# A change to a kernel

A Trainium2 kernel in raw Bass for eight cores. Each change is traced through the code before it is run; then its result is given, and at the end why.

## The inputs

The reference program's inputs, by name, type and shape, before any split over the cores:

~~~text
dense_ctx: float32 [1024, 16]
ids: int32 [1024, 39]
tbl_0: float32 [1000, 32]
tbl_1: float32 [1250, 32]
tbl_2: float32 [1000, 32]
tbl_3: float32 [1250, 32]
tbl_4: float32 [1000, 32]
tbl_5: float32 [1250, 32]
tbl_6: float32 [12500, 32]
tbl_7: float32 [1000, 32]
tbl_8: float32 [12500, 32]
tbl_9: float32 [12500, 32]
tbl_10: float32 [12500, 32]
tbl_11: float32 [125000, 32]
tbl_12: float32 [1250, 32]
tbl_13: float32 [1000, 32]
tbl_14: float32 [12500, 32]
tbl_15: float32 [125000, 32]
tbl_16: float32 [1250, 32]
tbl_17: float32 [1250, 32]
tbl_18: float32 [125000, 32]
tbl_19: float32 [12500, 32]
tbl_20: float32 [125000, 32]
tbl_21: float32 [125000, 32]
tbl_22: float32 [12500, 32]
tbl_23: float32 [12500, 32]
tbl_24: float32 [1250, 32]
tbl_25: float32 [1000, 32]
tbl_26: float32 [125000, 32]
tbl_27: float32 [12500, 32]
tbl_28: float32 [12500, 32]
tbl_29: float32 [12500, 32]
tbl_30: float32 [1000, 32]
tbl_31: float32 [1250, 32]
tbl_32: float32 [1000, 32]
tbl_33: float32 [1000, 32]
tbl_34: float32 [12500, 32]
tbl_35: float32 [1250, 32]
tbl_36: float32 [12500, 32]
tbl_37: float32 [1250, 32]
tbl_38: float32 [12500, 32]
W_top1: float32 [208, 512]
b_top1: float32 [512]
W_top2: float32 [512, 256]
b_top2: float32 [256]
W_top3: float32 [256, 1]
L0_rec_W1: float32 [1521, 128]
L0_rec_W2: float32 [2496, 128]
~~~

## The kernel

This version passes the check below. Lines that stand in the diff are not repeated here, as marked.

~~~python
from contextlib import ExitStack
import numpy as np
import concourse.bass as bass
from concourse import mybir
# ... lines 5 to 10 stand in the diff
B = B_ALL // CORES
K1, K2 = 128, 128
H = K1 // 2
DENSE = 16
TOP1, TOP2 = 512, 256
P = 128
Q = P // D
R = 4
BLOCK = Q * R
NBLK = B // BLOCK
NB = R * P
A = P // BLOCK
GATHERS = -(-F // A)
FPAD = GATHERS * A
PARTS = 3
PF = PARTS * FPAD
GROUPS = 3
GF = GROUPS * F
SHIFTS = [4, 3]
# ... lines 30 to 70 stand in the diff
            return ctx.enter_context(nc.sbuf_tensor(name, shape, dt))
        def pb(name, shape):
            return ctx.enter_context(nc.psum_tensor(name, shape, F32))
        def sem(name):
            return ctx.enter_context(nc.semaphore(name))
        ids_raw = sb("ids_raw", [P, NBLK + 1, GATHERS], mybir.dt.int32)
        idx = sb("idx", [P, NBLK, GATHERS], mybir.dt.int32)
# ... lines 78 to 135 stand in the diff
        parts_ready = sem("parts_ready")
        xt_in_psum = sem("xt_in_psum")
# ... lines 138 to 146 stand in the diff
        h1_turned = sem("h1_turned")
        h1_ready = sem("h1_ready")
# ... lines 149 to 370 stand in the diff
        def _(pe):
# ... lines 372 to 499 stand in the diff
    nc = bacc.Bacc("TRN2", target_bir_lowering=False, num_devices=1)
    per_core = [{} for _ in range(CORES)]
    def give(name, a, split=False):
        whole = None if split else np.ascontiguousarray(a)
        for core, arrays in enumerate(per_core):
            arrays[name] = np.ascontiguousarray(a[core]) if split else whole
        a = per_core[0][name]
        return nc.dram_tensor(name, a.shape, mybir.dt.from_np(a.dtype), kind="ExternalInput").ap()
    tables = [np.asarray(inputs[f"tbl_{f}"]) for f in range(F)]
    fields = np.minimum(np.arange(FPAD), F - 1)
    ids = np.asarray(inputs["ids"])[:, fields].reshape(CORES, NBLK, Q, R, GATHERS, A)
    ids = ids.transpose(0, 2, 3, 5, 1, 4).reshape(CORES, P, NBLK, GATHERS)
    start = np.concatenate([[0], np.cumsum([len(t) for t in tables])]).astype(np.int32)[fields]
    start = np.tile(start.reshape(GATHERS, A).T, (BLOCK, 1))
    ids = np.concatenate([ids, np.broadcast_to(start[None, :, None], (CORES, P, 1, GATHERS))], axis=2)
    w1 = np.asarray(inputs["L0_rec_W1"]).reshape(F, F, K1)
    forward = np.zeros((GF, CHUNKS, H), w1.dtype)
    mirrored = np.zeros((GF, CHUNKS, H), w1.dtype)
    for p in range(RIGHTS):
        for s in range(SHIFTS[p]):
            i, j = pair_fields(p, s)
            forward[:, chunk(s, p)], mirrored[:, chunk(s, p)] = w1[i, j, 0:H], w1[j, i, 0:H]
    forward[(GROUPS - 1) * F:, chunk(0, RIGHTS - 1)] = 0
    mirrored[(GROUPS - 1) * F:, chunk(0, RIGHTS - 1)] = 0
    w2 = np.asarray(inputs["L0_rec_W2"]).reshape(F, H, K2)
    w2_rows = np.zeros((P, I2, K2), w2.dtype)
    for odd in range(2):
        steps = len(range(odd, F, 2))
        w2_rows[odd * H:(odd + 1) * H, :steps] = w2[odd::2].transpose(1, 0, 2)
    kept = np.zeros((2, P, KEPT_STEPS, K1 - H), w1.dtype)
    for at, n, i in kept_places():
        kept[0, at:at + i + 1, n] = w1[i, :i + 1, H:]
        kept[1, at:at + i, n] = w1[:i, i, H:]
    out = nc.dram_tensor("out", (B, 1), F32, kind="ExternalOutput").ap()
    dlrm_tower(
        nc, give("ids", ids, split=True), give("table", np.concatenate(tables)),
        give("one_hot", one_hot()), give("identity", np.eye(P, dtype=np.float32)),
        give("w1_pairs", forward), give("w1_mirrored", mirrored),
        give("w1_kept", kept[0]), give("w1_kept_mirrored", kept[1]), give("w2", w2_rows),
        give("w_top1", np.asarray(inputs["W_top1"])),
        give("b_top1", np.asarray(inputs["b_top1"]).reshape(M1, P).T),
        give("w_top2", np.asarray(inputs["W_top2"]).reshape(M1, P, TOP2).transpose(1, 0, 2)),
        give("b_top2", np.asarray(inputs["b_top2"]).reshape(M2, P).T),
        give("w_top3", np.asarray(inputs["W_top3"]).reshape(M2, P).T),
        give("dense_t", np.asarray(inputs["dense_ctx"]).reshape(CORES, B, DENSE).transpose(0, 2, 1), split=True), out)
    results = run_bass_kernel_spmd(nc, per_core, core_ids=list(range(CORES))).results
    return np.concatenate([results[core]["out"] for core in range(CORES)], axis=0)
~~~

## The check

Each version is built for the chip and then run in the instruction-level simulator with its race detector on. The run must end, and the outputs must be finite and agree with the reference within bounds. A version can fail by a data race, a semaphore race, a deadlock, NaN or inf, wrong values, a read of memory that it has not written, or a refusal by the build. The simulator fills memory that was never written with NaN and refuses most reads of bytes that still belong to an earlier tile.

## Change 1, to the kernel above

~~~diff
--- before.py
+++ after.py
@@ -5,6 +5,7 @@
 from concourse.alu_op_type import AluOpType as ALU
 F32 = mybir.dt.float32
 BF16 = mybir.dt.bfloat16
+U16 = mybir.dt.uint16
 ACT = mybir.ActivationFunctionType
 CORES = 8
 B_ALL, F, D = 1024, 39, 32
@@ -30,41 +31,43 @@
 RIGHTS = len(SHIFTS)
 LEFTS = max(SHIFTS)
 CHUNKS = sum(SHIFTS)
-SHIFT_ROWS = 120
 HALF = NB // 2
 QF = Q * F
 GRAM = H + F
-DIAGS = 3
 RUNS = 2
 RRUN = R // RUNS
 I2 = -(-F // 2)
-LOW = D
-LOW_STEPS = LOW // 4
-HIGH_STEPS = -(-(F - LOW) // 2)
-KEPT_STEPS = LOW_STEPS + HIGH_STEPS
-KEPT_WAIT = 7
+KEPT_STEPS = I2
 M1, M2 = TOP1 // P, TOP2 // P
-EARLY = 2
 PIECES = [(0, GATHERS - 1), (GATHERS - 1, GATHERS)]
+UNITS = [(0, 1), (2, 3), (4, 5), (6,), (7,)]
+LEFT_BANKS = 3
+PROD_SLOTS = 4
+DIAGS = 4
+LEAD = 3
+ONE = 0x3F80
+def unit_of(n):
+    return next(u for u, blocks in enumerate(UNITS) if n in blocks)
 def partners(s):
     return sum(s < n for n in SHIFTS)
 def chunk(s, p):
     return sum(partners(t) for t in range(s)) + p
+def shift_of(c):
+    return next(s for s in range(LEFTS) if c < chunk(s, partners(s)))
 def pair_fields(p, s):
     g, i = np.divmod(np.arange(GF), F)
     return (i + s) % F, (i + CHUNKS * g + sum(SHIFTS[:p + 1]) - 1) % F
 def kept_places():
-    low = [(LOW * (i % 4), i // 4, i) for i in range(LOW)]
-    high = [(H * ((i - LOW) % 2), LOW_STEPS + (i - LOW) // 2, i) for i in range(LOW, F)]
-    return low + high
+    return [(H * (i % 2), i // 2, i) for i in range(F)]
 def one_hot():
-    out = np.zeros((PF, 1 + RIGHTS, P), np.float32)
-    arrays = [np.arange(P) % F] + [pair_fields(p, 0)[1] for p in range(RIGHTS)]
+    out = np.zeros((P, LEFTS + RIGHTS + 1, P), np.uint16)
+    arrays = [pair_fields(0, s)[0] for s in range(LEFTS)] + [pair_fields(p, 0)[1] for p in range(RIGHTS)]
     for n, field in enumerate(arrays):
         for part in range(PARTS):
-            out[part * FPAD + field, n, np.arange(len(field))] = 1.0
+            out[part * FPAD + field, n, np.arange(GF)] = ONE
+    out[np.arange(P), LEFTS + RIGHTS, np.arange(P)] = ONE
     return out
-def dlrm_tower(nc, ids, table, one_hot_sel, identity, w1_pairs, w1_mirrored, w1_kept, w1_kept_mirrored,
+def dlrm_tower(nc, ids, table, one_hot_bits, identity, w1_pairs, w1_mirrored, w1_kept, w1_kept_mirrored,
                w2, w_top1, b_top1, w_top2, b_top2, w_top3, dense_t, out):
     with ExitStack() as ctx:
         def sb(name, shape, dt=F32):
@@ -78,58 +81,63 @@
         rows = sb("rows", [P, NBLK, GATHERS, D])
         xh = sb("xh", [P, NBLK, R, H + PF])
         xt = sb("xt", [PF, 2, NB], BF16)
-        left = sb("left", [P, 2, LEFTS, NB])
-        prod = sb("prod", [GF, 2, CHUNKS, NB])
-        h1t = sb("h1t", [P, 2, HALF])
+        right = sb("right", [P, 2, RIGHTS, NB])
+        prod = sb("prod", [GF, PROD_SLOTS, CHUNKS, NB])
+        h1t = sb("h1t", [P, 2, NB])
         xdiag = sb("xdiag", [P, DIAGS, R, Q, F])
         gh = sb("gh", [P, I2, NBLK, Q, R])
         gx = sb("gx", [P, KEPT_STEPS, NBLK, Q, R])
-        sel = sb("sel", [PF, 1 + RIGHTS, P], BF16)
+        bits = sb("bits", [P, LEFTS + RIGHTS + 1, P], U16)
         ident = sb("ident", [P, P])
-        ident_b = sb("ident_b", [P, P], BF16)
         w1s = sb("w1s", [GF, CHUNKS, H])
+        w1a = sb("w1a", [GF, CHUNKS, H])
+        w1b = sb("w1b", [GF, CHUNKS, H])
         w2s = sb("w2s", [P, I2, K2])
         w1k = sb("w1k", [P, KEPT_STEPS, K1 - H])
         w1k_a = sb("w1k_a", [P, KEPT_STEPS, K1 - H])
         w1k_b = sb("w1k_b", [P, KEPT_STEPS, K1 - H])
-        wt1a = sb("wt1a", [K2, TOP1])
-        wt1b = sb("wt1b", [H + DENSE, TOP1])
+        wt1_2 = sb("wt1_2", [K2, TOP1])
+        wt1_1 = sb("wt1_1", [P, TOP1])
+        wt1_d = sb("wt1_d", [DENSE, TOP1])
         wt2 = sb("wt2", [P, M1, TOP2])
         wt3 = sb("wt3", [P, M2])
         bt1 = sb("bt1", [P, M1])
         bt2 = sb("bt2", [P, M2])
-        z2 = sb("z2", [K2, B])
-        z1 = sb("z1", [H + DENSE, B])
+        dense = sb("dense", [DENSE, B])
+        z = sb("z", [P, 2, B])
         t1 = sb("t1", [P, M1, B])
         t2 = sb("t2", [P, M2, B])
         y = sb("y", [1, B])
-        sel_raw = sb("sel_raw", [PF, 1 + RIGHTS, P])
-        w1a = sb("w1a", [GF, CHUNKS, H])
-        w1b = sb("w1b", [GF, CHUNKS, H])
-        ps_right = pb("ps_right", [P, 2, RIGHTS, NB])
-        ps_main = pb("ps_main", [P, 2, NB])
-        ps_left = pb("ps_left", [P, NB])
+        ps_left = pb("ps_left", [P, LEFT_BANKS, NB])
+        ps_turn = pb("ps_turn", [P, NB])
+        ps_main = pb("ps_main", [P, NB])
+        ps_h1 = pb("ps_h1", [P, NB])
         ps_gram = pb("ps_gram", [P, NB])
-        ps_xt = ps_left[:].bitcast(BF16)[0:PF, 0:NB]
+        ps_z = pb("ps_z", [P, NB])
+        ps_xt = ps_turn[:].bitcast(BF16)[0:PF, 0:NB]
         high = xh[:].bitcast(BF16)[:, :, :, 2 * H + 1::2]
-        banks = ps_right[:].rearrange("p s r n -> p (s r) n")
-        NBANKS = 2 * RIGHTS
-        gram_banks = [ps_left, ps_gram]
-        def gram_of(k):
-            src = gram_banks[k][:, 0:RRUN * QF].rearrange("j (r q i) -> j i q r", r=RRUN, q=Q)
-            return src, slice(k * RRUN, (k + 1) * RRUN)
+        picks = bits[:].bitcast(BF16)
+        ident_b = picks[:, LEFTS + RIGHTS, :]
+        top1_bank = [ps_left[:, m, 0:B] for m in range(LEFT_BANKS)] + [ps_main[:, 0:B]]
+        top2_bank = [ps_z[:, 0:B], ps_gram[:, 0:B]]
+        def gram_bank(v):
+            return ps_gram if v % 2 == 0 else ps_h1
+        def gram_of(v):
+            src = gram_bank(v)[:, 0:RRUN * QF].rearrange("j (r q i) -> j i q r", r=RRUN, q=Q)
+            n, k = divmod(v, RUNS)
+            return src, n, slice(k * RRUN, (k + 1) * RRUN)
         ids_in = sem("ids_in")
-        consts_in = sem("consts_in")
+        bits_in = sem("bits_in")
+        w1_in = sem("w1_in")
+        ident_in = sem("ident_in")
         weights_in = sem("weights_in")
         idx_ready = sem("idx_ready")
         gathered = [[sem(f"gathered{n}_{piece}") for piece in range(len(PIECES))] for n in range(NBLK)]
         out_done = sem("out_done")
         diag_zeroed = sem("diag_zeroed")
-        sel_ready = sem("sel_ready")
-        ident_ready = sem("ident_ready")
+        gx_zeroed = sem("gx_zeroed")
         w1_added = sem("w1_added")
         w1_ready = sem("w1_ready")
-        gx_zeroed = sem("gx_zeroed")
         w1k_ready = sem("w1k_ready")
         x_turned = sem("x_turned")
         rest_ready = sem("rest_ready")
@@ -138,9 +146,8 @@
         xt_ready = sem("xt_ready")
         diag_ready = sem("diag_ready")
         left_in_psum = sem("left_in_psum")
-        left_ready = sem("left_ready")
-        shifted = [[sem(f"shifted{n}_{s}") for s in range(LEFTS)] for n in range(2)]
         right_in_psum = sem("right_in_psum")
+        right_ready = sem("right_ready")
         prod_ready = sem("prod_ready")
         prod_used = sem("prod_used")
         h1t_ready = sem("h1t_ready")
@@ -149,222 +156,238 @@
         gram_full = sem("gram_full")
         gh_ready = sem("gh_ready")
         gx_ready = sem("gx_ready")
-        bank_full = sem("bank_full")
-        bank_read = sem("bank_read")
+        z_full = sem("z_full")
+        kept_full = sem("kept_full")
+        z2_ready = sem("z2_ready")
+        z1_ready = sem("z1_ready")
+        top_full = sem("top_full")
+        by_act = sem("by_act")
+        by_dve = sem("by_dve")
+        y_ready = sem("y_ready")
         block = ctx.enter_context(nc.Block())
-        order = ([("sum2",), ("kept",)] + [("top1", m) for m in range(M1)] + [("top2", m) for m in range(M2)]
-                 + [("top3", 0)])
-        use = {what: n for n, what in enumerate(order)}
-        bank = {what: banks[:, n % NBANKS] for what, n in use.items()}
-        bank["kept",] = ps_main[:, NBLK % 2]
-        fourth = [slice(n * I2 // 4, (n + 1) * I2 // 4) for n in range(4)]
-        weights = [(w2s[:, fourth[0]], w2[:, fourth[0]]), (bt1[:], b_top1),
-                   (w2s[:, fourth[1]], w2[:, fourth[1]]), (bt2[:], b_top2),
-                   (w2s[:, fourth[2]], w2[:, fourth[2]]), (wt3[:], w_top3),
-                   (w2s[:, fourth[3]], w2[:, fourth[3]]), (z1[H:], dense_t),
-                   (w1k_a[:], w1_kept), (wt1b[0:H], w_top1[0:H]),
-                   (w1k_b[:], w1_kept_mirrored), (wt1b[H:], w_top1[H + K2:]),
-                   (wt1a[:], w_top1[H:H + K2]), (wt2[:], w_top2)]
-        PER_BLOCK = 2
+        weights = [(w2s[:], w2), (w1k_a[:], w1_kept), (w1k_b[:], w1_kept_mirrored),
+                   (wt2[:], w_top2), (wt1_2[:], w_top1[H:H + K2]),
+                   (wt1_1[0:H], w_top1[0:H]), (wt1_1[H:], w_top1[0:H]), (wt1_d[:], w_top1[H + K2:]),
+                   (dense[:], dense_t), (bt1[:], b_top1), (bt2[:], b_top2), (wt3[:], w_top3)]
+        W_ALL = 16 * len(weights)
+        PER_BLOCK = 3
         @block.sync
         def _(sp):
             sp.dma_start(ids_raw[:], ids).then_inc(ids_in, 16)
-            for dst, src in ((ident[:], identity), (sel_raw[:], one_hot_sel), (w1a[:], w1_pairs),
-                             (w1b[:], w1_mirrored)):
-                sp.dma_start(dst, src).then_inc(consts_in, 16)
-            for n in range(NBLK):
-                sp.wait_ge(left_ready, n + 1)
-                if n >= 2:
-                    sp.wait_ge(prod_ready, LEFTS * (n - 1))
-                for s in range(1, LEFTS):
-                    sp.dma_start(left[0:SHIFT_ROWS, n % 2, s], left[s:s + SHIFT_ROWS, n % 2, 0])\
-                      .then_inc(shifted[n % 2][s], 16)
+            sp.dma_start(bits[:], one_hot_bits).then_inc(bits_in, 16)
+            sp.dma_start(w1a[:], w1_pairs).then_inc(w1_in, 16)
+            sp.dma_start(w1b[:], w1_mirrored).then_inc(w1_in, 16)
+            sp.dma_start(ident[:], identity).then_inc(ident_in, 16)
+            for n in range(-(-len(weights) // PER_BLOCK)):
+                sp.wait_ge(prod_ready, LEFTS * (n + 1))
                 for dst, src in weights[PER_BLOCK * n:PER_BLOCK * (n + 1)]:
                     sp.dma_start(dst, src).then_inc(weights_in, 16)
         @block.gpsimd
         def _(pool):
+            def gather(n, g):
+                piece = next(k for k, (first, end) in enumerate(PIECES) if first <= g < end)
+                nc.gpsimd.indirect_dma_start(
+                    rows[:, n, g, :], None, table,
+                    bass.IndirectOffsetOnAxis(ap=idx[:, n, g:g + 1], axis=0)).then_inc(gathered[n][piece], 16)
+            def pace(n, g):
+                p = LEFTS * (n - LEAD)
+                if g == 2:
+                    pool.wait_ge(parts_ready, len(PIECES) * (n - LEAD + 2))
+                else:
+                    pool.wait_ge(prod_ready, p + (g if g > 2 else g + 1))
             pool.wait_ge(idx_ready, 1)
             for n in range(NBLK):
-                for piece, (first, end) in enumerate(PIECES):
-                    for g in range(first, end):
-                        nc.gpsimd.indirect_dma_start(
-                            rows[:, n, g, :], None, table,
-                            bass.IndirectOffsetOnAxis(ap=idx[:, n, g:g + 1], axis=0)).then_inc(gathered[n][piece], 16)
+                for g in range(GATHERS):
+                    if n >= LEAD:
+                        pace(n, g)
+                    gather(n, g)
         @block.vector
         def _(dve):
             dve.wait_ge(ids_in, 16)
             nc.vector.tensor_tensor(idx[:], ids_raw[:, 0:NBLK], ids_raw[:, NBLK:].broadcast_to([P, NBLK, GATHERS]),
                                     ALU.add).then_inc(idx_ready, 1)
+            nc.vector.memset(gx[D:H], 0.0).then_inc(gx_zeroed, 1)
             nc.vector.memset(xdiag[:], 0.0).then_inc(diag_zeroed, 1)
-            nc.vector.memset(gx[D:H, LOW_STEPS:], 0.0).then_inc(gx_zeroed, 1)
-            dve.wait_ge(consts_in, 64)
+            dve.wait_ge(w1_in, 32)
             nc.vector.tensor_tensor(w1s[:], w1a[:], w1b[:], ALU.add).then_inc(w1_added, 1)
             dve.wait_ge(w1_added, 1)
             same = chunk(SHIFTS[0] - 1, 0)
             nc.vector.tensor_copy(w1s[0:F, same, :], w1a[0:F, same, :]).then_inc(w1_ready, 1)
-            def x_part(n, part, piece):
+            def x_part(part, piece):
                 first, end = PIECES[piece]
                 return slice(H + part * FPAD + first * A, H + part * FPAD + end * A)
             def high_half(n, part, piece):
-                at = x_part(n, part, piece)
+                at = x_part(part, piece)
                 return high[:, n, :, at.start - H:at.stop - H]
             def turn(n, piece):
                 first, end = PIECES[piece]
                 dve.wait_ge(gathered[n][piece], 16 * (end - first))
-                nc.vector.transpose(xh[:, n, :, x_part(n, 0, piece)].rearrange("p r (g a) -> p g r a", a=A),
+                nc.vector.transpose(xh[:, n, :, x_part(0, piece)].rearrange("p r (g a) -> p g r a", a=A),
                                     rows[:, n, first:end].rearrange("p g (r a) -> p g r a", a=A)).then_inc(x_turned, 1)
             def split_once(n, piece):
                 dve.wait_ge(x_turned, len(PIECES) * n + piece + 1)
-                nc.vector.tensor_tensor(xh[:, n, :, x_part(n, 1, piece)], xh[:, n, :, x_part(n, 0, piece)],
+                nc.vector.tensor_tensor(xh[:, n, :, x_part(1, piece)], xh[:, n, :, x_part(0, piece)],
                                         high_half(n, 0, piece), ALU.subtract).then_inc(rest_ready, 1)
             def split_twice(n, piece):
                 dve.wait_ge(rest_ready, len(PIECES) * n + piece + 1)
-                nc.vector.tensor_tensor(xh[:, n, :, x_part(n, 2, piece)], xh[:, n, :, x_part(n, 1, piece)],
+                nc.vector.tensor_tensor(xh[:, n, :, x_part(2, piece)], xh[:, n, :, x_part(1, piece)],
                                         high_half(n, 1, piece), ALU.subtract).then_inc(parts_ready, 1)
             def bring(n):
-                pieces = range(len(PIECES))
-                if n == 0:
-                    for piece in pieces:
-                        turn(n, piece)
-                        split_once(n, piece)
-                        split_twice(n, piece)
-                else:
-                    for piece in pieces:
-                        turn(n, piece)
-                    for piece in pieces:
-                        split_once(n, piece)
-                    for piece in pieces:
-                        split_twice(n, piece)
+                for piece in range(len(PIECES)):
+                    turn(n, piece)
+                    split_once(n, piece)
+                    split_twice(n, piece)
             def products(n, s):
+                dve.wait_ge(left_in_psum, LEFTS * n + s + 1)
                 if s == 0:
-                    dve.wait_ge(left_ready, n + 1)
-                    dve.wait_ge(right_in_psum, n + 1)
-                else:
-                    dve.wait_ge(shifted[n % 2][s], 16 * (n // 2 + 1))
-                if n >= 2:
-                    dve.wait_ge(prod_used, LEFTS * (n - 2) + s + 1)
+                    dve.wait_ge(right_ready, RIGHTS * (n + 1))
+                if n >= PROD_SLOTS:
+                    dve.wait_ge(prod_used, LEFTS * unit_of(n - PROD_SLOTS) + s + 1)
                 ps = partners(s)
-                nc.vector.tensor_tensor(prod[:, n % 2, chunk(s, 0):chunk(s, ps), :], ps_right[0:GF, n % 2, 0:ps, :],
-                                        left[0:GF, n % 2, s].unsqueeze(1).broadcast_to([GF, ps, NB]),
-                                        ALU.mult).then_inc(prod_ready, 1)
-            for n in range(-1, NBLK):
-                if 0 <= n:
-                    products(n, 0)
+                left = ps_left[0:GF, (LEFTS * n + s) % LEFT_BANKS]
+                nc.vector.tensor_tensor(prod[:, n % PROD_SLOTS, chunk(s, 0):chunk(s, ps), :],
+                                        left.unsqueeze(1).broadcast_to([GF, ps, NB]),
+                                        right[0:GF, n % 2, 0:ps, :], ALU.mult).then_inc(prod_ready, 1)
+            def move_gram(v):
+                dve.wait_ge(gram_full, v + 1)
+                src, n, r = gram_of(v)
+                for odd in range(2):
+                    steps = len(range(odd, F, 2))
+                    last = nc.vector.tensor_copy(gh[odd * H:(odd + 1) * H, 0:steps, n, :, r], src[0:H, odd::2])
+                last.then_inc(gh_ready, 1)
+                for odd in range(2):
+                    steps = len(range(odd, F, 2))
+                    last = nc.vector.tensor_copy(gx[odd * H:odd * H + F, 0:steps, n, :, r], src[H:GRAM, odd::2])
+                last.then_inc(gx_ready, 1)
+            bring(0)
+            for n in range(NBLK):
+                products(n, 0)
+                products(n, 1)
                 if n + 1 < NBLK:
                     bring(n + 1)
-                if 0 <= n:
-                    for s in range(1, LEFTS):
-                        products(n, s)
-            dve.wait_ge(weights_in, 16 * len(weights))
-            nc.vector.tensor_tensor(w1k[:], w1k_a[:], w1k_b[:], ALU.add).then_inc(w1k_ready, 1)
-            for n, k in [(n, k) for n in (NBLK - 2, NBLK - 1) for k in range(RUNS)]:
-                dve.wait_ge(gram_full, RUNS * n + k + 1)
-                dve.wait_ge(gx_ready, RUNS * n + k)
-                src, r = gram_of(k)
-                for a in range(4):
-                    nc.vector.tensor_copy(gx[a * LOW:(a + 1) * LOW, 0:LOW_STEPS, n, :, r], src[H:H + LOW, a:LOW:4])
-                for odd in range(2):
-                    steps = len(range(LOW + odd, F, 2))
-                    last = nc.vector.tensor_copy(gx[odd * H:odd * H + F, LOW_STEPS:LOW_STEPS + steps, n, :, r],
-                                                 src[H:GRAM, LOW + odd::2])
-                last.then_inc(gx_ready, 1)
+                products(n, 2)
+                products(n, 3)
+                if n == NBLK - 2:
+                    dve.wait_ge(weights_in, W_ALL)
+                    nc.vector.tensor_tensor(w1k[:], w1k_a[:], w1k_b[:], ALU.add).then_inc(w1k_ready, 1)
+            move_gram(RUNS * NBLK - 1)
+            dve.wait_ge(kept_full, 1)
+            nc.vector.tensor_copy(z[:, 1, :], ps_turn[:, 0:B]).then_inc(z1_ready, 1)
+            for full, dst, src, bias in ((2, t1[:, 1], top1_bank[1], bt1[:, 1:2]),
+                                         (4, t1[:, 3], top1_bank[3], bt1[:, 3:4]),
+                                         (6, t2[:, 1], top2_bank[1], bt2[:, 1:2])):
+                dve.wait_ge(top_full, full)
+                nc.vector.tensor_scalar(dst, src, bias, 0.0, op0=ALU.add, op1=ALU.max).then_inc(by_dve, 1)
         @block.scalar
         def _(act):
-            act.wait_ge(consts_in, 64)
-            nc.scalar.copy(ident_b[:], ident[:]).then_inc(ident_ready, 1)
-            nc.scalar.copy(sel[:], sel_raw[:]).then_inc(sel_ready, 1)
             def move_xt(n):
                 act.wait_ge(xt_in_psum, n + 1)
                 if n >= 2:
-                    act.wait_ge(right_in_psum, n - 1)
+                    act.wait_ge(left_in_psum, LEFTS * (n - 1))
                 nc.scalar.copy(xt[:, n % 2], ps_xt).then_inc(xt_ready, 1)
-            def move_left(n):
-                act.wait_ge(left_in_psum, n + 1)
+            def move_right(n, p):
+                act.wait_ge(right_in_psum, RIGHTS * n + p + 1)
                 if n >= 2:
-                    act.wait_ge(prod_ready, LEFTS * (n - 2) + 1)
-                    for s in range(1, LEFTS):
-                        act.wait_ge(shifted[n % 2][s], 16 * (n // 2))
-                nc.scalar.copy(left[:, n % 2, 0], ps_left[:]).then_inc(left_ready, 1)
+                    act.wait_ge(prod_ready, LEFTS * (n - 1))
+                nc.scalar.copy(right[:, n % 2, p], ps_turn[:]).then_inc(right_ready, 1)
+            def move_h1t(u):
+                act.wait_ge(prod_used, LEFTS * (u + 1))
+                if u >= 2:
+                    act.wait_ge(h1_turned, u - 1)
+                cols = slice(0, HALF * len(UNITS[u]))
+                nc.scalar.copy(h1t[:, u % 2, cols], ps_main[:, cols]).then_inc(h1t_ready, 1)
+            def move_h1(u):
+                act.wait_ge(h1_turned, u + 1)
+                first = UNITS[u][0]
+                if len(UNITS[u]) == 2:
+                    dst = xh[:, first:first + 2, :, 0:H]
+                    src = ps_h1[:].rearrange("p (r n k) -> p n r k", r=R, n=2)
+                else:
+                    dst = xh[:, first, :, 0:H].rearrange("p (b r) k -> p r b k", b=2)
+                    src = ps_h1[:, 0:HALF].rearrange("p (r b k) -> p r b k", r=R // 2, b=2)
+                nc.scalar.copy(dst, src).then_inc(h1_ready, 1)
+            def move_gh(v):
+                act.wait_ge(gram_full, v + 1)
+                src, n, r = gram_of(v)
+                for odd in range(2):
+                    steps = len(range(odd, F, 2))
+                    last = nc.scalar.copy(gh[odd * H:(odd + 1) * H, 0:steps, n, :, r], src[0:H, odd::2])
+                last.then_inc(gh_ready, 1)
+            def move_gx(v):
+                if v == 0:
+                    act.wait_ge(gx_zeroed, 1)
+                src, n, r = gram_of(v)
+                for odd in range(2):
+                    steps = len(range(odd, F, 2))
+                    last = nc.scalar.copy(gx[odd * H:odd * H + F, 0:steps, n, :, r], src[H:GRAM, odd::2])
+                last.then_inc(gx_ready, 1)
             def make_diag(n):
+                if n == 0:
+                    act.wait_ge(diag_zeroed, 1)
                 if n >= DIAGS:
                     act.wait_ge(gram_full, RUNS * (n - DIAGS + 1))
-                if n == 0:
-                    act.wait_ge(diag_zeroed, 1)
                 act.wait_ge(x_turned, len(PIECES) * (n + 1))
                 for q in range(Q):
                     at = slice(q * D, (q + 1) * D)
                     done = nc.scalar.copy(xdiag[at, n % DIAGS, :, q, :], xh[at, n, :, H:GRAM])
                 done.then_inc(diag_ready, 1)
-            def move_h1t(n):
-                act.wait_ge(prod_used, LEFTS * (n + 1))
-                if n >= 2:
-                    act.wait_ge(h1_turned, n - 1)
-                nc.scalar.copy(h1t[:, n % 2, :], ps_main[:, n % 2, 0:HALF]).then_inc(h1t_ready, 1)
-            def move_h1(n):
-                act.wait_ge(h1_turned, n + 1)
-                dst = xh[:, n, :, 0:H].rearrange("p (b r) k -> p r b k", b=2)
-                nc.scalar.copy(dst, ps_main[:, n % 2, HALF:NB].rearrange("p (r b k) -> p r b k", r=R // 2, b=2))\
-                  .then_inc(h1_ready, 1)
-            def move_gh(n, k):
-                act.wait_ge(gram_full, RUNS * n + k + 1)
-                src, r = gram_of(k)
-                for odd in range(2):
-                    steps = len(range(odd, F, 2))
-                    last = nc.scalar.copy(gh[odd * H:(odd + 1) * H, 0:steps, n, :, r], src[0:H, odd::2])
-                last.then_inc(gh_ready, 1)
-            def move_gx(n, k):
-                if n == 0 and k == 0:
-                    act.wait_ge(gx_zeroed, 1)
-                act.wait_ge(gram_full, RUNS * n + k + 1)
-                src, r = gram_of(k)
-                for a in range(4):
-                    nc.scalar.copy(gx[a * LOW:(a + 1) * LOW, 0:LOW_STEPS, n, :, r], src[H:H + LOW, a:LOW:4])
-                for odd in range(2):
-                    steps = len(range(LOW + odd, F, 2))
-                    last = nc.scalar.copy(gx[odd * H:odd * H + F, LOW_STEPS:LOW_STEPS + steps, n, :, r],
-                                          src[H:GRAM, LOW + odd::2])
-                last.then_inc(gx_ready, 1)
-            for n in range(-1, NBLK + 1):
-                gram_now = 0 <= n - 1
-                feed = n + 1 < NBLK
-                if gram_now:
-                    move_h1t(n - 1)
-                if feed:
+            def move_gram(n, k):
+                move_gh(RUNS * n + k)
+                move_gx(RUNS * n + k)
+            move_xt(0)
+            move_right(0, 0)
+            move_right(0, 1)
+            make_diag(0)
+            for n in range(NBLK - 2):
+                u = unit_of(n) - 1
+                if n % 2 == 0:
+                    if u >= 0:
+                        move_h1t(u)
                     move_xt(n + 1)
-                if n == NBLK:
-                    move_gh(n - 2, 0)
-                if 0 <= n - 2:
-                    move_gh(n - 2, 1)
-                if 0 <= n - 2 and n < NBLK:
-                    move_gx(n - 2, 1)
-                if feed:
-                    move_left(n + 1)
-                if gram_now:
-                    move_h1(n - 1)
-                if feed:
+                    if u >= 0:
+                        move_h1(u)
+                    move_right(n + 1, 0)
+                    if u >= 0:
+                        move_gram(n - 2, 0)
+                    move_right(n + 1, 1)
                     make_diag(n + 1)
-                if gram_now and n != NBLK - 1:
-                    move_gh(n - 1, 0)
-                if gram_now and n < NBLK - 1:
-                    move_gx(n - 1, 0)
-            move_gh(NBLK - 1, 1)
-            act.wait_ge(bank_full, use["sum2",] + 1)
-            nc.scalar.copy(z2[:], bank["sum2",][:, 0:B]).then_inc(bank_read, 1)
-            act.wait_ge(bank_full, use["kept",] + 1)
-            for half in range(2):
-                last = nc.scalar.copy(z1[0:K1 - H, half * B // 2:(half + 1) * B // 2],
-                                      bank["kept",][half * H:(half + 1) * H, 0:B // 2])
-            last.then_inc(bank_read, 1)
-            act.wait_ge(weights_in, 16 * len(weights))
-            for stage, count, dst, bias in (("top1", M1, t1, bt1), ("top2", M2, t2, bt2)):
-                for m in range(count):
-                    act.wait_ge(bank_full, use[stage, m] + 1)
-                    nc.scalar.activation(dst[:, m, :], bank[stage, m][:, 0:B], ACT.Relu,
-                                         bias=bias[:, m:m + 1]).then_inc(bank_read, 1)
-            last = use["top3", 0]
-            act.wait_ge(bank_full, last + 1)
-            nc.scalar.copy(y[:], bank["top3", 0][0:1, 0:B]).then_inc(bank_read, 1)
-            act.wait_ge(bank_read, last + 1)
+                    if u >= 0:
+                        move_gram(n - 2, 1)
+                else:
+                    if n >= 3:
+                        move_gram(n - 2, 0)
+                        move_gram(n - 2, 1)
+                    move_xt(n + 1)
+                    move_right(n + 1, 0)
+                    move_right(n + 1, 1)
+                    make_diag(n + 1)
+            move_h1t(2)
+            move_h1(2)
+            move_gram(4, 0)
+            move_gram(4, 1)
+            move_gram(5, 0)
+            move_gram(5, 1)
+            move_xt(7)
+            move_right(7, 0)
+            move_right(7, 1)
+            make_diag(7)
+            move_h1t(3)
+            move_h1(3)
+            move_gram(6, 0)
+            move_gram(6, 1)
+            move_h1t(4)
+            move_h1(4)
+            move_gram(7, 0)
+            act.wait_ge(z_full, 1)
+            nc.scalar.copy(z[:, 0, :], ps_z[:, 0:B]).then_inc(z2_ready, 1)
+            for full, dst, src, bias in ((1, t1[:, 0], top1_bank[0], bt1[:, 0:1]),
+                                         (3, t1[:, 2], top1_bank[2], bt1[:, 2:3]),
+                                         (5, t2[:, 0], top2_bank[0], bt2[:, 0:1])):
+                act.wait_ge(top_full, full)
+                nc.scalar.activation(dst, src, ACT.Relu, bias=bias).then_inc(by_act, 1)
+            act.wait_ge(top_full, 7)
+            nc.scalar.copy(y[:], ps_h1[0:1, 0:B]).then_inc(y_ready, 1)
+            act.wait_ge(y_ready, 1)
             act.dma_start(out.rearrange("b o -> o b"), y[:]).then_inc(out_done, 16)
             act.wait_ge(out_done, 16)
         @block.tensor
@@ -372,128 +395,187 @@
             def turn_x(n):
                 pe.wait_ge(parts_ready, len(PIECES) * (n + 1))
                 if n >= 1:
-                    pe.wait_ge(left_ready, n)
-                if n >= 3:
-                    pe.wait_ge(gh_ready, RUNS * (n - 3) + 1)
-                    pe.wait_ge(gx_ready, RUNS * (n - 3) + 1)
+                    pe.wait_ge(right_ready, RIGHTS * n)
                 for r in range(R):
-                    last = nc.tensor.transpose(ps_xt[:, r * P:(r + 1) * P], high[:, n, r], ident_b[:])
+                    last = nc.tensor.transpose(ps_xt[:, r * P:(r + 1) * P], high[:, n, r], ident_b)
                 last.then_inc(xt_in_psum, 1)
-            def spread(n):
+            def spread_right(n, p):
                 pe.wait_ge(xt_ready, n + 1)
-                nc.tensor.matmul(ps_left[:], sel[:, 0, :], xt[:, n % 2, :], start=True, stop=True)\
-                  .then_inc(left_in_psum, 1)
-                if n >= 2:
-                    pe.wait_ge(prod_ready, LEFTS * (n - 1))
-                for p in range(RIGHTS):
-                    last = nc.tensor.matmul(ps_right[:, n % 2, p, :], sel[:, 1 + p, :], xt[:, n % 2, :],
+                if p >= 1:
+                    pe.wait_ge(right_ready, RIGHTS * n + p)
+                nc.tensor.matmul(ps_turn[:], picks[0:PF, LEFTS + p, :], xt[:, n % 2, :], start=True, stop=True)\
+                  .then_inc(right_in_psum, 1)
+            def spread_left(n, s):
+                pe.wait_ge(xt_ready, n + 1)
+                at = LEFTS * n + s
+                if at >= LEFT_BANKS:
+                    pe.wait_ge(prod_ready, at - LEFT_BANKS + 1)
+                nc.tensor.matmul(ps_left[:, at % LEFT_BANKS], picks[0:PF, s, :], xt[:, n % 2, :],
+                                 start=True, stop=True).then_inc(left_in_psum, 1)
+            def contract(u, chunks):
+                blocks = UNITS[u]
+                for c in chunks:
+                    s = shift_of(c)
+                    if c == 0 and u == 0:
+                        pe.wait_ge(w1_ready, 1)
+                    if c == 0 and u >= 1:
+                        pe.wait_ge(h1t_ready, u)
+                    pe.wait_ge(prod_ready, LEFTS * blocks[-1] + s + 1)
+                    for half in range(2):
+                        if len(blocks) == 2:
+                            cols, x = slice(0, NB), prod[:, blocks[half] % PROD_SLOTS, c, :]
+                        else:
+                            cols = slice(0, HALF)
+                            x = prod[:, blocks[0] % PROD_SLOTS, c, half * HALF:(half + 1) * HALF]
+                        last = nc.tensor.matmul(ps_main[half * H:(half + 1) * H, cols], w1s[:, c, :], x,
+                                                start=(c == 0), stop=(c == CHUNKS - 1))
+                    if c == chunk(s, partners(s)) - 1:
+                        last.then_inc(prod_used, 1)
+            def turn_h1(u):
+                if u == 0:
+                    pe.wait_ge(ident_in, 16)
+                pe.wait_ge(h1t_ready, u + 1)
+                if u >= 1:
+                    pe.wait_ge(gh_ready, RUNS * (UNITS[u - 1][-1] + 1))
+                    pe.wait_ge(gx_ready, RUNS * (UNITS[u - 1][-1] + 1))
+                for r in range(R * len(UNITS[u]) // 2):
+                    at = slice(r * P, (r + 1) * P)
+                    last = nc.tensor.transpose(ps_h1[:, at], h1t[:, u % 2, at], ident[:])
+                last.then_inc(h1_turned, 1)
+            def grams(n, k):
+                v = RUNS * n + k
+                pe.wait_ge(h1_ready, unit_of(n) + 1)
+                pe.wait_ge(diag_ready, n + 1)
+                if v >= 2:
+                    pe.wait_ge(gh_ready, v - 1)
+                    pe.wait_ge(gx_ready, v - 1)
+                for i in range(RRUN):
+                    r = k * RRUN + i
+                    last = nc.tensor.matmul(gram_bank(v)[0:GRAM, i * QF:(i + 1) * QF], xh[:, n, r, 0:GRAM],
+                                            xdiag[:, n % DIAGS, r].rearrange("p q i -> p (q i)"),
                                             start=True, stop=True)
-                last.then_inc(right_in_psum, 1)
-            def contract(n, s):
-                if n == 0 and s == 0:
-                    pe.wait_ge(w1_ready, 1)
-                if n >= 2 and s == 0:
-                    pe.wait_ge(h1_ready, n - 1)
-                pe.wait_ge(prod_ready, LEFTS * n + s + 1)
-                for c in range(chunk(s, 0), chunk(s, partners(s))):
-                    for half in range(2):
-                        last = nc.tensor.matmul(ps_main[half * H:(half + 1) * H, n % 2, 0:HALF], w1s[:, c, :],
-                                                prod[:, n % 2, c, half * HALF:(half + 1) * HALF],
-                                                start=(c == 0), stop=(c == CHUNKS - 1))
-                last.then_inc(prod_used, 1)
-            def turn_h1(n):
-                pe.wait_ge(h1t_ready, n + 1)
-                for r in range(R // 2):
-                    at = slice(r * P, (r + 1) * P)
-                    last = nc.tensor.transpose(ps_main[:, n % 2, HALF:NB][:, at], h1t[:, n % 2, at], ident[:])
-                last.then_inc(h1_turned, 1)
-            def grams(n):
-                pe.wait_ge(h1_ready, n + 1)
-                pe.wait_ge(diag_ready, n + 1)
-                pe.wait_ge(left_ready, min(n + 3, NBLK))
-                for k in range(RUNS):
-                    if n >= 1:
-                        pe.wait_ge(gh_ready, RUNS * (n - 1) + k + 1)
-                        pe.wait_ge(gx_ready, RUNS * (n - 1) + k + 1)
-                    for i in range(RRUN):
-                        r = k * RRUN + i
-                        last = nc.tensor.matmul(gram_banks[k][0:GRAM, i * QF:(i + 1) * QF], xh[:, n, r, 0:GRAM],
-                                                xdiag[:, n % DIAGS, r].rearrange("p q i -> p (q i)"),
-                                                start=True, stop=True)
-                    last.then_inc(gram_full, 1)
-            def sum2():
-                pe.wait_ge(prod_ready, LEFTS * NBLK)
-                pe.wait_ge(weights_in, 16 * len(weights))
-                pe.wait_ge(gh_ready, RUNS * NBLK)
-                for n in range(I2):
+                last.then_inc(gram_full, 1)
+            def sum2(steps, first, end):
+                if steps.start == 0:
+                    pe.wait_ge(weights_in, W_ALL)
+                    pe.wait_ge(gh_ready, RUNS * end)
+                for n in steps:
                     of = slice(0, P if 2 * n + 1 < F else H)
-                    last = nc.tensor.matmul(bank["sum2",][:, 0:B], w2s[of, n, :],
-                                            gh[of, n].rearrange("k j q r -> k (j q r)"),
+                    last = nc.tensor.matmul(ps_z[:, first * BLOCK:end * BLOCK], w2s[of, n, :],
+                                            gh[of, n, first:end].rearrange("k j q r -> k (j q r)"),
                                             start=(n == 0), stop=(n == I2 - 1))
-                last.then_inc(bank_full, 1)
-            def kept(half, steps):
-                if half == 0:
-                    pe.wait_ge(weights_in, 16 * len(weights))
+                return last
+            def kept(steps):
+                if steps.start == 0:
                     pe.wait_ge(w1k_ready, 1)
-                    pe.wait_ge(h1_ready, NBLK - 1)
-                pe.wait_ge(gx_ready, RUNS * (half + 1) * NBLK // 2)
+                    pe.wait_ge(gx_ready, RUNS * NBLK)
                 for n in steps:
-                    of = slice(0, P if n < LOW_STEPS else F if n == KEPT_STEPS - 1 else H + F)
-                    last = nc.tensor.matmul(bank["kept",][half * H:(half + 1) * H, 0:B // 2], w1k[of, n, :],
-                                            gx[of, n, half * NBLK // 2:(half + 1) * NBLK // 2]
-                                            .rearrange("k j q r -> k (j q r)"),
-                                            start=(n == 0), stop=(n == KEPT_STEPS - 1))
-                if half == 1:
-                    last.then_inc(bank_full, 1)
-            def top(stage, outputs, operands):
-                for k, (x, weight, made_by) in enumerate(operands):
-                    pe.wait_ge(bank_read, use[made_by] + 1)
-                    for m in outputs:
-                        c = use[stage, m]
-                        if k == 0 and c - NBANKS >= 0:
-                            pe.wait_ge(bank_read, c - NBANKS + 1)
-                        w = weight(m)
-                        last = nc.tensor.matmul(bank[stage, m][0:w.shape[-1], 0:B], w, x[:],
-                                                start=(k == 0), stop=(k == len(operands) - 1))
-                        if k == len(operands) - 1:
-                            last.then_inc(bank_full, 1)
-            pe.wait_ge(ident_ready, 1)
-            pe.wait_ge(sel_ready, 1)
-            for n in range(-1, NBLK + 1):
-                main = 0 <= n < NBLK
-                feed = n + 1 < NBLK
-                gram_now = 0 <= n - 1
-                if main and n + 1 <= EARLY:
-                    contract(n, 0)
-                if feed:
-                    turn_x(n + 1)
-                if gram_now and n + 1 <= EARLY:
-                    turn_h1(n - 1)
-                if main and n + 1 > EARLY:
-                    contract(n, 0)
-                if feed:
-                    spread(n + 1)
-                if gram_now and n + 1 > EARLY:
-                    turn_h1(n - 1)
-                if n == NBLK:
-                    kept(0, range(KEPT_WAIT))
-                if main:
-                    contract(n, 1)
-                if gram_now and n != NBLK - 1:
-                    grams(n - 1)
-                if main:
-                    for s in range(2, LEFTS):
-                        contract(n, s)
-                if n == NBLK - 1:
-                    grams(n - 1)
-            kept(0, range(KEPT_WAIT, KEPT_STEPS))
-            sum2()
-            kept(1, range(KEPT_STEPS))
-            top("top1", range(M1), [(z2, lambda m: wt1a[:, m * P:(m + 1) * P], ("sum2",)),
-                                    (z1, lambda m: wt1b[:, m * P:(m + 1) * P], ("kept",))])
-            top("top2", range(M2), [(t1[:, k], lambda m, k=k: wt2[:, k, m * P:(m + 1) * P], ("top1", k))
-                                    for k in range(M1)])
-            top("top3", range(1), [(t2[:, k], lambda m, k=k: wt3[:, k:k + 1], ("top2", k)) for k in range(M2)])
+                    of = slice(0, F if n == KEPT_STEPS - 1 else H + F)
+                    half = slice(n % 2 * H, (n % 2 + 1) * H)
+                    last = nc.tensor.matmul(ps_turn[half, 0:B], w1k[of, n, :], gx[of, n].rearrange("k j q r -> k (j q r)"),
+                                            start=(n < 2), stop=(n >= KEPT_STEPS - 2))
+                return last
+            def columns(m):
+                return slice(m * P, (m + 1) * P)
+            pe.wait_ge(bits_in, 16)
+            turn_x(0)
+            spread_right(0, 0)
+            spread_left(0, 0)
+            spread_right(0, 1)
+            spread_left(0, 1)
+            spread_left(0, 2)
+            for n in range(NBLK - 2):
+                f = n + 1
+                u = unit_of(n)
+                if n % 2 == 0:
+                    if n >= 2:
+                        contract(u - 1, range(4, 5))
+                    spread_left(n, 3)
+                    if n >= 2:
+                        contract(u - 1, range(5, CHUNKS))
+                    turn_x(f)
+                    if n >= 2:
+                        turn_h1(u - 1)
+                    spread_right(f, 0)
+                    if n >= 2:
+                        grams(n - 2, 0)
+                    spread_left(f, 0)
+                    spread_right(f, 1)
+                    spread_left(f, 1)
+                    if n >= 2:
+                        grams(n - 2, 1)
+                    spread_left(f, 2)
+                else:
+                    if n >= 3:
+                        grams(n - 2, 0)
+                    spread_left(n, 3)
+                    contract(u, range(0, 2))
+                    if n >= 3:
+                        grams(n - 2, 1)
+                    contract(u, range(2, 3))
+                    turn_x(f)
+                    contract(u, range(3, 4))
+                    spread_right(f, 0)
+                    spread_left(f, 0)
+                    spread_right(f, 1)
+                    spread_left(f, 1)
+                    spread_left(f, 2)
+            contract(2, range(4, 5))
+            spread_left(6, 3)
+            contract(2, range(5, CHUNKS))
+            turn_h1(2)
+            grams(4, 0)
+            grams(4, 1)
+            contract(3, range(0, 2))
+            grams(5, 0)
+            grams(5, 1)
+            contract(3, range(2, 4))
+            turn_x(7)
+            sum2(range(0, 4), 0, 6)
+            spread_right(7, 0)
+            spread_left(7, 0)
+            contract(3, range(4, 6))
+            spread_right(7, 1)
+            spread_left(7, 1)
+            contract(3, range(6, CHUNKS))
+            spread_left(7, 2)
+            sum2(range(4, 8), 0, 6)
+            spread_left(7, 3)
+            turn_h1(3)
+            contract(4, range(0, 2))
+            grams(6, 0)
+            contract(4, range(2, 4))
+            grams(6, 1)
+            contract(4, range(4, 6))
+            sum2(range(8, 12), 0, 6)
+            contract(4, range(6, CHUNKS))
+            sum2(range(12, 14), 0, 6)
+            turn_h1(4)
+            sum2(range(14, 16), 0, 6)
+            grams(7, 0)
+            grams(7, 1)
+            sum2(range(16, I2), 0, 6)
+            for m in range(M1):
+                nc.tensor.matmul(top1_bank[m], wt1_d[:, columns(m)], dense[:], start=True, stop=False)
+            kept(range(0, KEPT_STEPS)).then_inc(kept_full, 1)
+            sum2(range(0, I2), 6, 8).then_inc(z_full, 1)
+            pe.wait_ge(z1_ready, 1)
+            pe.wait_ge(z2_ready, 1)
+            for m in range(M1):
+                nc.tensor.matmul(top1_bank[m], wt1_1[:, columns(m)], z[:, 1, :], start=False, stop=False)
+                nc.tensor.matmul(top1_bank[m], wt1_2[:, columns(m)], z[:, 0, :], start=False, stop=True)\
+                  .then_inc(top_full, 1)
+            for k in range(M1):
+                pe.wait_ge(by_act if k % 2 == 0 else by_dve, k // 2 + 1)
+                for m in range(M2):
+                    last = nc.tensor.matmul(top2_bank[m], wt2[:, k, columns(m)], t1[:, k], start=(k == 0),
+                                            stop=(k == M1 - 1))
+                    if k == M1 - 1:
+                        last.then_inc(top_full, 1)
+            for k in range(M2):
+                pe.wait_ge(by_act if k == 0 else by_dve, 3)
+                last = nc.tensor.matmul(ps_h1[0:1, 0:B], wt3[:, k:k + 1], t2[:, k], start=(k == 0), stop=(k == M2 - 1))
+            last.then_inc(top_full, 1)
 def kernel(**inputs):
     from concourse import bacc
     from concourse.bass_utils import run_bass_kernel_spmd
~~~

### Trace

Step 1. The diff in order.
- Constants: U16, UNITS, LEFT_BANKS 3, PROD_SLOTS 4, DIAGS 4, LEAD 3, KEPT_STEPS 20; new unit_of and shift_of; kept_places splits by parity; one_hot becomes uint16 [128,7,128].
- Buffers: `right`, four-slot prod, h1t of 512 columns, bits, wt1_1/wt1_2/wt1_d, dense, z; PSUM becomes ps_left (3 banks), ps_turn, ps_main, ps_h1, ps_gram, ps_z.
- Semaphores: bits_in, w1_in, ident_in, right_ready, z_full, kept_full, z1_ready, z2_ready, top_full, by_act, by_dve, y_ready.
- SP: shift DMAs removed, weights paced by prod_ready. Pool: gathers paced. DVE, ACT, PE: new orders, head reworked.

Step 2. Space. PSUM is 3+5=8 banks of 2 KiB, exactly full. SBUF: prod 57,344 bytes, xh 23,552, w2s, gh and gx 10,240 each, w1k trio 15,360, xdiag 9,984, right 8,192, the rest about 35 KB: near 180 KB, well under 208 KiB.

Step 3. Selectors. LEFTS=4, RIGHTS=2, partners 2,2,2,1, chunks start at 0,2,4,6. Left row s picks (i+s)%F, right row p picks j, which does not depend on s. `w1[i, j]` in kernel() uses the same function. 0x3F80 is bf16 1.0. Plane 6 is the identity, read as ident_b. Rows 117..127 of the spreads are zero and never multiplied. PE waits `bits_in` 16, the only writer.

Step 4. ps_turn. turn_x(n) waits right_ready 2n; spread_right(n,0) waits xt_ready n+1; p=1 waits right_ready 2n+1. Each overwrite follows the ACT read. xt slot n%2: move_xt waits left_in_psum 4(n-1), the last left of block n-2. The rights of n-2 were issued earlier, and matmuls complete in program order. Slot `right` n%2: move_right waits prod_ready 4(n-1). Closed.

Step 5. ps_left. For at=4n+s, bank at%3, the wait is prod_ready at-2, i.e. the product at-3 is done. at=3: 1; at=15: 13; at=31: 29. The lefts are issued in order 0..31, including (6,3),(7,0),(7,1),(7,2),(7,3).

Step 6. prod slots. contract(u) raises prod_used after c=1,3,5,6, four per unit. products(4,0) waits 1; products(7,3) waits 4*1+4=8, unit 1, finished at PE n=4. A pair unit waits prod_ready of its second block, which implies the first. Closed.

Step 7. Does the start run through? PE: x0, right00, left00, right01 (right_ready 1), left01, left02. DVE makes products 1 and 2, then bring(1). PE left03 waits 1, turn_x(1) waits parts 4. ACT moves xt1 and right10; left10 waits prod 2; right11 waits 3; left12 waits prod 4, for which left03 is already issued. It runs.

Step 8. Middle trip n=4. PE: contract(1,4) needs prod 15; left43 needs 17; contract(1,5..6) gives prod_used 8; turn_x(5) needs parts 12, made after products(4,1). turn_h1(1) needs h1t_ready 2 and gh_ready 4, given at ACT n=3. ACT: h1t(1), xt5, h1(1), right50, gram(2,0), right51, gram(2,1). PE: right50, grams(2,0), left50, right51, left51, grams(2,1). The orders agree. make_diag(5) needs gram_full 4, reached.

Step 9. Tail. turn_h1(2) needs gh 8; grams(4,*) need gh 7 and 8; contract(3,0) needs prod 25; grams(5,*) follow; sum2 start needs gh_ready 12, which ACT gives before move_xt(7). Weights end at prod_ready 16. right71 needs right_ready 15; left73 needs prod 29, whose right_ready 16 is from move_right(7,1). turn_h1(3) needs h1t 4 and gh 12; contract(4) needs prod 29..32; turn_h1(4) needs gh 14, and ACT moves 6,0 and 6,1 before h1t(4). grams(7,0) waits 13, grams(7,1) 14. No cycle. Pool: gather(7,2) waits parts 12, bring(5), earlier than bring(7).

Step 10. ps_h1 holds turned h1 and odd grams. turn_h1(u) waits for all moves of unit u-1; grams(.,1) wait h1_ready of their unit and the move of v-2. v=15 waits gh and gx 14 and h1_ready 5. No overlap. ps_main: contract c=0 waits h1t_ready u.

Step 11. Layout. Pair unit: half is the block, so transposed columns are (r n k), as move_h1 reads. Single unit: half b holds r-values 2b and 2b+1, columns (r b k), dst `(b r)`. Both fit. Only columns 0:256 are used for singles.

Step 12. Is gh_ready a semaphore race? `move_gram(RUNS * NBLK - 1)` on DVE and `move_gram(7, 0)` on ACT increment without mutual order. Waits up to 14 are passed before gram_full 16, which DVE awaits, so DVE cannot meet them. The only later waits are 16, which need all sixteen increments; no wait names 15. The same holds for gx_ready. The two write different r columns and read different banks. The ambiguity has no wait to act on.

Step 13. NaN in kept? It reads rows 0:103, step 19 rows 0:39. Rows 39..63 come from `memset(gx[D:H], 0.0)`, and ACT waits gx_zeroed. DVE's own later write is ordered through gram_full. Weight rows there are host zeros. Parity n%2 sums into two halves; wt1_1 repeats the 64 rows, so the matmul over 128 adds them. start for n<2 clears different quadrants, as the Trainium skill's PSUM page gives the zero region per bank and written quadrants.

Step 14. sum2 second group: columns 96:128 of ps_z with start=True. The page says bits are cleared, not data, and the first group is complete by step 19. Columns 0:96 survive.

Step 15. Head banks. Dense matmuls into ps_left need products 32 done: contract(4,6) waited 32. ps_main: turn_h1(4) waited h1t 5. ps_turn: right_ready 16 via prod 29. No further start reaches those four banks before `stop=True`. ps_z reuse follows z2_ready; ps_gram and ps_h1 follow gx_ready 16. top_full runs 1..4, 5, 6, 7, matching the consumers; by_act and by_dve reach 3 each. Biases are loaded before PE's W_ALL wait, and top_full carries that to ACT; DVE waited W_ALL.

Step 16. Operands. products takes one PSUM input and one SBUF input; the tensor_scalar bias is [P,1] SBUF; Pool touches no PSUM. w1k is summed after W_ALL, and PE waits w1k_ready.

Step 17. Nothing traced fails. The riskiest new access is the pair of unordered final increments on gh_ready and gx_ready, closed by `pe.wait_ge(gx_ready, RUNS * NBLK)` and sum2's wait of 16. Next is ps_left reuse, closed by `pe.wait_ge(prod_ready, at - LEFT_BANKS + 1)`. The forecast is that the version passes.

Verdict before the run: it passes the check (chance of passing: 86 in 100).

### Result

The version passed the check. It also gave the right result on a Trainium2 chip.

## Why change 1 passed

A near version failed with a data race:

~~~text
PsumBankConflict: PSUM bank conflict (core 0): Activation READ(ps_z) and the earlier DVE READ(ps_z) both use PSUM bank 7, partitions 0-31, and nothing orders them: the earlier instruction is DVE instruction #91 and engine Activation is only synchronized with DVE instructions through #90.
Prior Instruction I-424 : DVE TensorCopy wait:S[z_full]>=1 out=[dt.float32@z_set+128:[[256, 128], [1, 128]]] in=[dt.float32@ps_z_set+128:[[512, 128], [1, 128]]]  update:S[z1_ready]++1
Current Instruction I-645 : ACT TensorCopy wait:S[z_full]>=1 out=[dt.float32@z_set:[[256, 128], [1, 128]]] in=[dt.float32@ps_z_set:[[512, 128], [1, 128]]]  update:S[z2_ready]++1
~~~

From that version to this one (the hunks that bear on the fault; one other is left out):

~~~diff
--- before.py
+++ after.py
@@ -119,7 +119,6 @@
         picks = bits[:].bitcast(BF16)
         ident_b = picks[:, LEFTS + RIGHTS, :]
-        z2_at, z1_at = slice(0, B), slice(B, 2 * B)
         top1_bank = [ps_left[:, m, 0:B] for m in range(LEFT_BANKS)] + [ps_main[:, 0:B]]
-        top2_bank = [ps_turn[:, 0:B], ps_gram[:, 0:B]]
+        top2_bank = [ps_z[:, 0:B], ps_gram[:, 0:B]]
         def gram_bank(v):
             return ps_gram if v % 2 == 0 else ps_h1
@@ -159,4 +158,5 @@
         gx_ready = sem("gx_ready")
         z_full = sem("z_full")
+        kept_full = sem("kept_full")
         z2_ready = sem("z2_ready")
         z1_ready = sem("z1_ready")
@@ -267,8 +271,7 @@
                     dve.wait_ge(weights_in, W_ALL)
                     nc.vector.tensor_tensor(w1k[:], w1k_a[:], w1k_b[:], ALU.add).then_inc(w1k_ready, 1)
-            move_gx(RUNS * (NBLK - 1))
-            move_gx(RUNS * (NBLK - 1) + 1)
-            dve.wait_ge(z_full, 1)
-            nc.vector.tensor_copy(z[:, 1, :], ps_z[:, z1_at]).then_inc(z1_ready, 1)
+            move_gram(RUNS * NBLK - 1)
+            dve.wait_ge(kept_full, 1)
+            nc.vector.tensor_copy(z[:, 1, :], ps_turn[:, 0:B]).then_inc(z1_ready, 1)
             for full, dst, src, bias in ((2, t1[:, 1], top1_bank[1], bt1[:, 1:2]),
                                          (4, t1[:, 3], top1_bank[3], bt1[:, 3:4]),
@@ -375,8 +378,7 @@
             move_h1t(4)
             move_h1(4)
-            move_gh(14)
-            move_gh(15)
+            move_gram(7, 0)
             act.wait_ge(z_full, 1)
-            nc.scalar.copy(z[:, 0, :], ps_z[:, z2_at]).then_inc(z2_ready, 1)
+            nc.scalar.copy(z[:, 0, :], ps_z[:, 0:B]).then_inc(z2_ready, 1)
             for full, dst, src, bias in ((1, t1[:, 0], top1_bank[0], bt1[:, 0:1]),
                                          (3, t1[:, 2], top1_bank[2], bt1[:, 2:3]),
@@ -471,6 +473,7 @@
                     of = slice(0, F if n == KEPT_STEPS - 1 else H + F)
                     half = slice(n % 2 * H, (n % 2 + 1) * H)
-                    nc.tensor.matmul(ps_z[half, z1_at], w1k[of, n, :], gx[of, n].rearrange("k j q r -> k (j q r)"),
-                                     start=(n < 2), stop=(n >= KEPT_STEPS - 2))
+                    last = nc.tensor.matmul(ps_turn[half, 0:B], w1k[of, n, :], gx[of, n].rearrange("k j q r -> k (j q r)"),
+                                            start=(n < 2), stop=(n >= KEPT_STEPS - 2))
+                return last
             def columns(m):
                 return slice(m * P, (m + 1) * P)
@@ -555,5 +558,5 @@
             for m in range(M1):
                 nc.tensor.matmul(top1_bank[m], wt1_d[:, columns(m)], dense[:], start=True, stop=False)
-            kept(range(0, KEPT_STEPS))
+            kept(range(0, KEPT_STEPS)).then_inc(kept_full, 1)
             sum2(range(0, I2), 6, 8).then_inc(z_full, 1)
             pe.wait_ge(z1_ready, 1)
~~~

The place most easily broken is the evacuation of the two sums, where ACT and DVE work side by side with no wait between them. Here `kept` writes `ps_turn` and raises `kept_full`; DVE waits for that and reads `ps_turn[:, 0:B]`. ACT waits for `z_full` and reads `ps_z[:, 0:B]`. The banks differ, so the two copies may overlap.

In the near version both results lay in `ps_z`, at `z2_at` and `z1_at`, and both engines waited only for `z_full`. The message names that pair: DVE's I-424 reads at offset 128, ACT's I-645 at offset 0, both in bank 7. Disjoint columns do not help. The deciding rule comes from the PSUM skill page and agrees with the message: two engines on one bank and quadrant must be ordered, reads against reads included.

The later reuse holds too. `top2_bank[0]` is `ps_z`, and PE writes it after `pe.wait_ge(z2_ready, 1)`. `kept` overwrites `ps_turn` only after `gx_ready` 16, a count that includes ACT's `move_gram(7, 0)`, which follows its last `move_right`. In the last grams, ACT takes run 14 from `ps_gram` while DVE takes run 15 from `ps_h1`.

The trace in hindsight. The forecast was right. Steps 4 to 9 decided it, by following each bank, slot and order through to block 7; the recount gives the same waits, such as `prod_ready` 29 for at=31 and `gh_ready` 14 for `grams(7,1)`. Step 12 settles the unordered final increments and notes that runs 14 and 15 use different banks. Step 15 covers the writes that reuse `ps_turn` and `ps_z`, but no step sets ACT's copy from `ps_z` against DVE's copy from `ps_turn`, the pair whose near form raced. The result leaves no doubt of the trace open. No step rested on left-out lines.

To carry over. When a change lets ScalarE and VectorE evacuate two PSUM results at once, check that the results lie in different banks or quadrants or that a wait orders the two reads; disjoint columns of one bank are not enough.
